# A change to a kernel

A Trainium2 kernel in raw Bass. Each change is traced through the code before it is run; then its result is given, and at the end why.

## The inputs

The reference program's inputs, by name, type and shape:

~~~text
x: float32 [6250, 256]
src: int32 [206250]
dst: int32 [206250]
L0_gnn_W: float32 [256, 256]
L0_gnn_att_src: float32 [4, 64]
L0_gnn_att_dst: float32 [4, 64]
L0_gnn_bias: float32 [256]
L0_ffn_ln_w: float32 [256]
L0_ffn_ln_b: float32 [256]
L0_ffn_W: float32 [256, 256]
L0_ffn_b: float32 [256]
~~~

## The kernel

This version passes the check below. Parts that the changes do not touch are left out, as marked.

~~~python
import concourse.bass as bass
from concourse import mybir
from contextlib import ExitStack
F32 = mybir.dt.float32
I32 = mybir.dt.int32
U32 = mybir.dt.uint32
ALU = mybir.AluOpType
ACT = mybir.ActivationFunctionType
AX = mybir.AxisListType
N, C, H, HID = 6250, 256, 4, 64
E_IN = 206250
P = 128
NT = -(-N // P)
NX = NT + NT % 2
TAIL = N - (NT - 1) * P
NODES = NX * P
ZROW = NT * P
ROW = C + H
T = 8
BE = P * T
NB = -(-E_IN // BE)
EPAD = NB * BE
STEPS = NB - 1 + NT
R = 5
assert STEPS % R == 0
LAG = 3
EL = 125
assert E_IN % EL == 0
EC = E_IN // EL
NEG = -1.0e30
SLOPE = 0.2
EPS = 1e-5
ITERS = 30
CH = 2
NC = NX // CH
U = 5
assert NC % U == 0
HS = 100.0
class Chain:
    def __init__(self, eng, sem, done=0):
        self.eng, self.sem, self.base, self.n, self.reg = eng, sem, done, 0, 0
    def add(self, ins):
        self.n += 1
        return ins.then_inc(self.sem, 1)
    def wait(self):
        self.eng.wait_ge(self.sem, self.reg + (self.base + self.n))
def turns(eng, count, body, chain=None):
    start = chain.n if chain else 0
    body(0)
    if chain:
        per = chain.n - start
        chain.base, chain.n = chain.base + chain.n, 0
    with eng.Fori(1, count) as i:
        if chain:
            chain.reg = (i - 1) * per
        body(i)
    if chain:
        assert chain.n == per
        chain.base, chain.n, chain.reg = chain.base + per * (count - 1), 0, 0
def wait_count(eng, sem, count):
    if isinstance(count, int) and count <= 0:
        return
    eng.wait_ge(sem, count)
def build(nc, x, src, dst, gW, att_src, att_dst, gbias, ln_w, ln_b, fW, fb, out):
    srcp = nc.dram_tensor("srcp", (EPAD,), U32).ap()
    dstp = nc.dram_tensor("dstp", (EPAD + 8,), F32).ap()
    haug = nc.dram_tensor("haug", (NODES, ROW), F32).ap()
    anode = nc.dram_tensor("anode", (NODES, H), F32).ap()
    agg = nc.dram_tensor("agg", (NT * P, ROW), F32).ap()
    with ExitStack() as ctx:
        sb = lambda name, shape, dt=F32: ctx.enter_context(nc.sbuf_tensor(name, shape, dt))
        sem = lambda name: ctx.enter_context(nc.semaphore(name))
        res = dict(
            X=sb("X", [P, NX, C]),
            ident=sb("ident", [P, P]),
            iota_k=sb("iota_k", [P, STEPS]),
            is_last_lane=sb("is_last_lane", [P, T]),
            head_reset=sb("head_reset", [P, T]),
# ... lines 79 to 84 left out
            base_k=sb("base_k", [P, STEPS]),
            first_k=sb("first_k", [P, STEPS]),
            keep_k=sb("keep_k", [P, STEPS]),
            tab_i=sb("tab_i", [1, 3, STEPS], I32),
            WT=sb("WT", [P, 2, C]),
# ... lines 90 to 96 left out
def prepare(nc, sem, res, x, src, dst, gW, att_src, att_dst, gbias, ln_w, ln_b, fW, fb,
            srcp, dstp, haug, anode):
    X, ident, iota_k, mv, rstd, nmr, ve = (res[n] for n in ("X", "ident", "iota_k", "mv", "rstd", "nmr", "ve"))
    bst, half_neg, is_last_lane, head_reset = (res[n] for n in ("bst", "half_neg", "is_last_lane", "head_reset"))
    base_k, first_k, keep_k, tab_i = (res[n] for n in ("base_k", "first_k", "keep_k", "tab_i"))
    WT, b100, gbb = res["WT"], res["b100"], res["gbb"]
    MB = NB - 1 - P
    with ExitStack() as ctx:
        sb = lambda name, shape, dt=F32: ctx.enter_context(nc.sbuf_tensor(name, shape, dt))
        pb = lambda name: ctx.enter_context(nc.psum_tensor(name, [P, 512], F32))
# ... lines 107 to 122 left out
        W = sb("W", [P, 2, C + 2 * H])
# ... lines 124 to 162 left out
        TURN = 2
# ... lines 164 to 211 left out
            def _(pool):
                ch = Chain(pool, s_pprep)
                nc.gpsimd.memset(X[:, NT - 1:NX, :], 0.0)
                nc.gpsimd.memset(padsrc[:, :], 0)
                ch.add(nc.gpsimd.memset(padrow[:, :], 8191.0))
                ch.wait()
                nc.gpsimd.memset(padrow[:, 0:1], -1.0).then_inc(s_pads, 1)
                nc.gpsimd.iota(iota_i[:, :], pattern=[[1, STEPS]], base=0, channel_multiplier=0)
                nc.gpsimd.iota(part_i[:, :], pattern=[[0, 1]], base=0, channel_multiplier=1)
                nc.gpsimd.iota(lane_i[:, :], pattern=[[1, T]], base=0, channel_multiplier=T).then_inc(s_iota, 1)
                nc.gpsimd.memset(ones[:, :], 1.0).then_inc(s_ones, 1)
                ch.add(nc.gpsimd.memset(half_neg[:, :], -0.5))
                ch.wait()
                pool.wait_ge(s_stats, 1)
                ch.add(nc.gpsimd.tensor_tensor(rstd[:, :], ve[:, :], half_neg[:, :], ALU.pow))
                ch.wait()
                ch.add(nc.gpsimd.tensor_tensor(nmr[:, :], rstd[:, :], mv[:, :, 0], ALU.mult))
                ch.wait()
                nc.gpsimd.tensor_scalar(nmr[:, :], nmr[:, :], -1.0, None, ALU.mult).then_inc(s_rstd, 1)
# ... lines 231 to 350 left out
def attend(nc, sem, res, srcp, dstp, haug, anode, agg):
    ident, iota_k, is_last_lane, head_reset = (res[n] for n in ("ident", "iota_k", "is_last_lane", "head_reset"))
    base_k, first_k, keep_k, tab_i = (res[n] for n in ("base_k", "first_k", "keep_k", "tab_i"))
    with ExitStack() as ctx:
        sb = lambda name, shape, dt=F32: ctx.enter_context(nc.sbuf_tensor(name, shape, dt))
        pb = lambda name: ctx.enter_context(nc.psum_tensor(name, [P, 512], F32))
        idx = sb("idx", [P, R, T], U32)
        dw = sb("dw", [P, R, T + 2])
        selfr = sb("selfr", [P, R, ROW])
        an = sb("an", [P, R, H])
        G = sb("G", [P, R, T, ROW])
        acc = sb("acc", [P, R, ROW])
        neq = sb("neq", [P, T + 1])
        ff = sb("ff", [P, T])
        tr = sb("tr", [P, 2 * H])
        rel = sb("rel", [P, T])
        fadd = sb("fadd", [P, H, T])
        onehot = sb("onehot", [P, T, P])
        onehotT = sb("onehotT", [P, T, P])
        sv = sb("sv", [P, H, T])
        seg = sb("seg", [P, H, T])
        ffT = sb("ffT", [H, P])
        run = sb("run", [H, P + 1])
        ent = sb("ent", [P, H, T])
        full = sb("full", [P, H, T])
        lastmax = sb("lastmax", [P, T, H + 1])
        absent = sb("absent", [P, 1])
        mx = sb("mx", [P, 2, H])
        zz = sb("zz", [P, 2, H])
        nodev = sb("nodev", [P, 3, H])
        dal = sb("dal", [P, H])
        alpha = sb("alpha", [P, H])
        scaled = sb("scaled", [P, ROW])
        ez = sb("ez", [P, T, H])
        el = sb("el", [P, T, H])
        ps_ot = [pb(f"ps_ot{i}") for i in range(2)]
        ps_tr = pb("ps_tr")
        ps_in = pb("ps_in")
        ps_mn = pb("ps_mn")
        ps_ex = pb("ps_ex")
        ps_sum = [pb(f"ps_sum{i}") for i in range(2)]
        TH = T // 2
        LOADS = 5
        s_ld = [sem(f"s_ld{u}") for u in range(R)]
        s_g = [sem(f"s_g{u}") for u in range(R)]
        s_st = [sem(f"s_st{u}") for u in range(R)]
        s_onehot = sem("s_onehot")
        s_ot = sem("s_ot")
        s_otc = sem("s_otc")
        s_tr = sem("s_tr")
        s_trT = sem("s_trT")
        s_ffT = sem("s_ffT")
        s_run = sem("s_run")
        s_enter = sem("s_enter")
        s_lastmax = sem("s_lastmax")
        s_mn = sem("s_mn")
        s_nodev = sem("s_nodev")
        s_ex = sem("s_ex")
        s_dal = sem("s_dal")
        s_alpha = sem("s_alpha")
        s_el = sem("s_el")
        s_w = sem("s_w")
        s_msg = sem("s_msg")
        s_sum = sem("s_sum")
        s_acc = sem("s_acc")
        s_datt = sem("s_datt")
        s_patt = sem("s_patt")
        TURNS = STEPS // R
        with nc.Block() as block:
            @block.sync
            def _(sp):
                def load(i, u):
                    k = i * R + u
                    wait_count(sp, s_acc, k + 1 - R)
                    sp.nop(nofuse=True)
                    eb = sp.value_load(tab_i[0:1, 0, bass.ds(k, 1)], min_val=0, max_val=EPAD - BE)
# ... lines 427 to 434 left out
                def store(i, u):
                    k = i * R + u
                    sp.wait_ge(s_acc, k + 1)
                    sp.nop(nofuse=True)
                    if u:
                        sp.wait_ge(s_st[u - 1], (i + 1) * 16)
                    else:
                        wait_count(sp, s_st[R - 1], i * 16)
                    sp.nop(nofuse=True)
                    nb = sp.value_load(tab_i[0:1, 1, bass.ds(k, 1)], min_val=0, max_val=(NT - 1) * P)
                    sp.dma_start(agg[bass.ds(nb, P), :], acc[:, u, :]).then_inc(s_st[u], 16)
                def traffic(i):
                    for u in range(R):
                        load(i, u)
                        if u >= LAG:
                            store(i, u - LAG)
                        elif not isinstance(i, int):
                            store(i - 1, u - LAG + R)
                turns(sp, TURNS, traffic)
                for u in range(R - LAG, R):
                    store(TURNS - 1, u)
                for u in range(R):
                    sp.wait_ge(s_st[u], TURNS * 16)
            @block.gpsimd
            def _(pool):
                def gather(i):
                    for u in range(R):
                        pool.wait_ge(s_ld[u], (i + 1) * (16 * LOADS))
                        pool.nop(nofuse=True)
                        for t in range(T):
                            pool.indirect_dma_start(
                                out=G[:, u, t, :], out_offset=None, in_=haug[:, :],
                                in_offset=bass.IndirectOffsetOnAxis(ap=idx[:, u, t:t + 1], axis=0),
                            ).then_inc(s_g[u], 16)
                turns(pool, TURNS, gather)
            @block.scalar
            def _(act):
                def weights(i):
                    for u in range(R):
                        k = i * R + u
                        act.wait_ge(s_ot, k + 1)
                        for b in range(2):
                            last = nc.scalar.activation(onehotT[:, b * TH:(b + 1) * TH, :],
                                                        ps_ot[b][:, :].rearrange("p (t e) -> p t e", e=P), ACT.Copy)
                        last.then_inc(s_otc, 1)
                        act.wait_ge(s_trT, k + 1)
                        nc.scalar.activation(ffT[:, :], ps_tr[0:H, P:2 * P], ACT.Copy).then_inc(s_ffT, 1)
                        act.wait_ge(s_dal, k + 1)
                        nc.scalar.activation(alpha[:, :], dal[:, :], ACT.Exp).then_inc(s_alpha, 1)
                        act.wait_ge(s_el, k + 1)
                        nc.scalar.activation(G[:, u, :, C:ROW], el[:, :, :], ACT.Exp).then_inc(s_w, 1)
                turns(act, TURNS, weights)
            @block.vector
            def _(dve):
# ... lines 489 to 491 left out
                v.memset(mx[:, :, :], 0.0)
                ch.add(v.memset(acc[:, R - 1, :], 0.0))
                ch.wait()
                def step(i):
                    for u in range(R):
                        k = i * R + u
                        col = bass.ds(k, 1)
                        prev = (u - 1) % R
                        dve.wait_ge(s_ld[u], (i + 1) * (16 * LOADS))
                        v.tensor_tensor(neq[:, :], dw[:, u, 1:T + 2], dw[:, u, 0:T + 1], ALU.not_equal)
                        v.tensor_scalar(ff[:, :], dw[:, u, 1:T + 1], dw[:, u, 0:1], NEG, ALU.not_equal, ALU.mult)
                        v.tensor_scalar(tr[:, H:2 * H], dw[:, u, T:T + 1].to_broadcast([P, H]), dw[:, u, 0:1], NEG,
                                        ALU.not_equal, ALU.mult)
                        v.tensor_scalar(rel[:, :], dw[:, u, 1:T + 1], base_k[:, col], None, ALU.subtract)
                        v.tensor_copy(nodev[:, 2, :], an[:, u, :])
                        v.scalar_tensor_tensor(out=mx[:, 0, :], in0=mx[:, 1, :], scalar=keep_k[:, col],
                                               in1=selfr[:, u, C:ROW], op0=ALU.mult, op1=ALU.add)
                        v.scalar_tensor_tensor(out=scaled[:, 0:C], in0=acc[:, prev, 0:C], scalar=keep_k[:, col],
                                               in1=selfr[:, u, 0:C], op0=ALU.mult, op1=ALU.add)
                        ch.add(v.tensor_scalar(scaled[:, C:ROW], acc[:, prev, C:ROW], keep_k[:, col],
                                               first_k[:, col], ALU.mult, ALU.add))
                        ch.wait()
                        v.scalar_tensor_tensor(out=fadd[:, :, :], in0=neq[:, 0:T].unsqueeze(1).to_broadcast([P, H, T]),
                                               scalar=NEG, in1=head_reset[:, :].unsqueeze(1).to_broadcast([P, H, T]),
                                               op0=ALU.mult, op1=ALU.add)
                        v.tensor_tensor(lastmax[:, :, H], neq[:, 1:T + 1], is_last_lane[:, :], ALU.max)
                        v.tensor_tensor(onehot[:, :, :], rel[:, :].unsqueeze(2).to_broadcast([P, T, P]),
                                        iota_k[:, 0:P].unsqueeze(1).to_broadcast([P, T, P]),
                                        ALU.is_equal).then_inc(s_onehot, 1)
                        dve.wait_ge(s_g[u], (i + 1) * (16 * T))
                        ch.add(v.tensor_copy(sv[:, :, :], G[:, u, :, C:ROW].rearrange("p t h -> p h t")))
                        ch.wait()
                        ch.add(v.tensor_tensor_scan(seg[:, :, :].rearrange("p h t -> p (h t)"),
                                                    fadd[:, :, :].rearrange("p h t -> p (h t)"),
                                                    sv[:, :, :].rearrange("p h t -> p (h t)"), NEG, ALU.add, ALU.max))
                        ch.wait()
                        v.tensor_copy(tr[:, 0:H], seg[:, :, T - 1]).then_inc(s_tr, 1)
                        dve.wait_ge(s_ffT, k + 1)
                        v.tensor_tensor_scan(run[:, 1:P + 1], ffT[:, :], ps_tr[0:H, 0:P], NEG,
                                             ALU.add, ALU.max).then_inc(s_run, 1)
                        dve.wait_ge(s_enter, k + 1)
                        ch.add(v.tensor_tensor(ent[:, :, :], ff[:, :].unsqueeze(1).to_broadcast([P, H, T]),
                                               ps_in[:, 0:H].unsqueeze(2).to_broadcast([P, H, T]), ALU.add))
                        ch.wait()
                        ch.add(v.tensor_tensor(full[:, :, :], seg[:, :, :], ent[:, :, :], ALU.max))
                        ch.wait()
                        v.tensor_tensor(lastmax[:, :, 0:H], full[:, :, :].rearrange("p h t -> p t h"),
                                        lastmax[:, :, H].unsqueeze(2).to_broadcast([P, T, H]),
                                        ALU.mult).then_inc(s_lastmax, 1)
                        dve.wait_ge(s_mn, k + 1)
                        ch.add(v.tensor_scalar(absent[:, :], ps_mn[:, H:H + 1], -1.0, -NEG, ALU.add, ALU.mult))
                        ch.wait()
                        ch.add(v.scalar_tensor_tensor(out=mx[:, 1, :], in0=ps_mn[:, 0:H], scalar=absent[:, :],
                                                      in1=mx[:, 0, :], op0=ALU.add, op1=ALU.max))
                        ch.wait()
                        ch.add(v.tensor_tensor(zz[:, :, :], mx[:, :, :],
                                               nodev[:, 2, :].unsqueeze(1).to_broadcast([P, 2, H]), ALU.add))
                        ch.wait()
                        v.scalar_tensor_tensor(out=nodev[:, 0:2, :], in0=zz[:, :, :], scalar=SLOPE, in1=zz[:, :, :],
                                               op0=ALU.mult, op1=ALU.max).then_inc(s_nodev, 1)
                        dve.wait_ge(s_nodev, k + 1)
                        v.tensor_tensor(dal[:, :], nodev[:, 0, :], nodev[:, 1, :], ALU.subtract).then_inc(s_dal, 1)
                        dve.wait_ge(s_alpha, k + 1)
                        v.tensor_tensor(scaled[:, 0:C].rearrange("p (h f) -> p h f", h=H),
                                        scaled[:, 0:C].rearrange("p (h f) -> p h f", h=H),
                                        alpha[:, :].unsqueeze(2).to_broadcast([P, H, HID]), ALU.mult)
                        ch.add(v.tensor_tensor(scaled[:, C:ROW], scaled[:, C:ROW], alpha[:, :], ALU.mult))
                        dve.wait_ge(s_ex, k + 1)
                        exv = ps_ex[:, 0:T * 2 * H].rearrange("p (t j h) -> p t j h", t=T, j=2)
                        ch.add(v.tensor_tensor(ez[:, :, :], G[:, u, :, C:ROW], exv[:, :, 1, :], ALU.add))
                        ch.wait()
                        ch.add(v.scalar_tensor_tensor(out=el[:, :, :], in0=ez[:, :, :], scalar=SLOPE, in1=ez[:, :, :],
                                                      op0=ALU.mult, op1=ALU.max))
                        ch.wait()
                        ch.add(v.tensor_tensor(ez[:, :, :], el[:, :, :], exv[:, :, 0, :], ALU.subtract))
                        ch.wait()
                        v.tensor_scalar(el[:, :, :], ez[:, :, :], 0.0, None, ALU.min).then_inc(s_el, 1)
                        dve.wait_ge(s_w, k + 1)
                        for b in range(2):
                            gh = G[:, u, b * TH:(b + 1) * TH, 0:C].rearrange("p t (h f) -> p t h f", h=H)
                            v.tensor_tensor(gh, gh, G[:, u, b * TH:(b + 1) * TH, C:ROW].unsqueeze(3)
                                            .to_broadcast([P, TH, H, HID]), ALU.mult).then_inc(s_msg, 1)
                        dve.wait_ge(s_sum, k + 1)
                        wait_count(dve, s_st[u], i * 16)
                        v.tensor_tensor(acc[:, u, :], scaled[:, :], ps_sum[u % 2][:, 0:ROW], ALU.add).then_inc(s_acc, 1)
                        dve.wait_ge(s_acc, k + 1)
                turns(dve, TURNS, step, ch)
            @block.tensor
            def _(pe):
                mm, xp = nc.tensor.matmul, nc.tensor.transpose
                def products(i):
                    for u in range(R):
                        k = i * R + u
                        pe.wait_ge(s_onehot, k + 1)
                        for t in range(T):
                            last = xp(ps_ot[t // TH][:, (t % TH) * P:(t % TH + 1) * P], onehot[:, t, :], ident[:, :])
                        last.then_inc(s_ot, 1)
                        pe.wait_ge(s_tr, k + 1)
                        xp(ps_tr[0:H, 0:P], tr[:, 0:H], ident[:, :])
                        xp(ps_tr[0:H, P:2 * P], tr[:, H:2 * H], ident[:, :]).then_inc(s_trT, 1)
                        pe.wait_ge(s_run, k + 1)
                        mm(ps_in[:, 0:H], run[:, 0:P], ident[0:H, 0:H], start=True, stop=True).then_inc(s_enter, 1)
                        pe.wait_ge(s_lastmax, k + 1)
                        for t in range(T):
                            last = mm(ps_mn[:, 0:H + 1], onehot[:, t, :], lastmax[:, t, :], start=(t == 0), stop=(t == T - 1))
                        last.then_inc(s_mn, 1)
                        pe.wait_ge(s_otc, k + 1)
                        pe.wait_ge(s_nodev, k + 1)
                        for t in range(T):
                            last = mm(ps_ex[:, t * 2 * H:(t + 1) * 2 * H], onehotT[:, t, :],
                                      nodev[:, 1:3, :].rearrange("p j h -> p (j h)"), start=True, stop=True)
                        last.then_inc(s_ex, 1)
                        for t in range(T):
                            if t % TH == 0:
                                pe.wait_ge(s_msg, 2 * k + (t // TH + 1))
                            last = mm(ps_sum[u % 2][:, 0:ROW], onehot[:, t, :], G[:, u, t, :], start=(t == 0), stop=(t == T - 1))
                        last.then_inc(s_sum, 1)
                turns(pe, TURNS, products)
def scan_ffn(nc, sem, res, agg, out):
    X, ident, mv, rstd, nmr, ve, bst, half_neg = (res[n] for n in ("X", "ident", "mv", "rstd", "nmr", "ve", "bst", "half_neg"))
    WT, b100, gbb = res["WT"], res["b100"], res["gbb"]
    QT = 7
    assert NT % QT == 0
    with ExitStack() as ctx:
        sb = lambda name, shape, dt=F32: ctx.enter_context(nc.sbuf_tensor(name, shape, dt))
        pb = lambda name: ctx.enter_context(nc.psum_tensor(name, [P, 512], F32))
# ... lines 618 to 630 left out
        XB = [0, 1, 2, 0, 1]
        XD = [2, 2, 5, 3, 3]
# ... lines 633 to 650 left out
        TURNS = NC // U
        ALL = ITERS * NC
# ... lines 653 to 662 left out
        with nc.Block() as block:
            @block.sync
            def _(sp):
                for b in range(NT // QT):
                    rows = agg[b * QT * P:(b + 1) * QT * P, :]
                    sp.dma_start(Hs[:, b * QT:(b + 1) * QT, :], rows[:, 0:C].rearrange("(t p) c -> p t c", p=P)).then_inc(s_agg, 16)
                sp.dma_start(den[:, :, :], agg[:, C:ROW].rearrange("(t p) h -> p t h", p=P)).then_inc(s_den, 16)
                sp.wait_ge(s_fin, 1)
                sp.dma_start(out[0:(NT - 1) * P, :].rearrange("(t p) c -> p t c", p=P), X[:, 0:NT - 1, :]).then_inc(s_out, 16)
                sp.dma_start(out[(NT - 1) * P:N, :], X[0:TAIL, NT - 1, :]).then_inc(s_out, 16)
                sp.wait_ge(s_out, 32)
# ... lines 674 to 723 left out
            def _(dve):
# ... lines 725 to 784 left out
                LEAD = 3
# ... lines 786 to 832 left out
def kernel(x, src, dst, L0_gnn_W, L0_gnn_att_src, L0_gnn_att_dst, L0_gnn_bias,
# ... lines 834 to 845 left out
    args = [nc.dram_tensor(n, a.shape, mybir.dt.from_np(a.dtype), kind="ExternalInput").ap() for n, a in arrays.items()]
    out = nc.dram_tensor("out", (N, C), F32, kind="ExternalOutput").ap()
# ... lines 848 to 850 left out
~~~

## The check

Each version is built for the chip and then run in the instruction-level simulator with its race detector on. The run must end, and the outputs must be finite and agree with the reference within bounds. A version can fail by a data race, a semaphore race, a deadlock, NaN or inf, wrong values, a read of memory that it has not written, or a refusal by the build. The simulator fills memory that was never written with NaN and refuses most reads of bytes that still belong to an earlier tile.

## Change 1, to the kernel above

~~~diff
--- before.py
+++ after.py
@@ -23,7 +23,7 @@
 STEPS = NB - 1 + NT
 R = 5
 assert STEPS % R == 0
-LAG = 3
+LAG = R
 EL = 125
 assert E_IN % EL == 0
 EC = E_IN // EL
@@ -44,19 +44,20 @@
         return ins.then_inc(self.sem, 1)
     def wait(self):
         self.eng.wait_ge(self.sem, self.reg + (self.base + self.n))
-def turns(eng, count, body, chain=None):
-    start = chain.n if chain else 0
-    body(0)
+def turns(eng, count, body, chain=None, written=1):
+    for i in range(written):
+        start = chain.n if chain else 0
+        body(i)
     if chain:
         per = chain.n - start
         chain.base, chain.n = chain.base + chain.n, 0
-    with eng.Fori(1, count) as i:
+    with eng.Fori(written, count) as i:
         if chain:
-            chain.reg = (i - 1) * per
+            chain.reg = (i - written) * per
         body(i)
     if chain:
         assert chain.n == per
-        chain.base, chain.n, chain.reg = chain.base + per * (count - 1), 0, 0
+        chain.base, chain.n, chain.reg = chain.base + per * (count - written), 0, 0
 def wait_count(eng, sem, count):
     if isinstance(count, int) and count <= 0:
         return
@@ -351,50 +352,58 @@
 def attend(nc, sem, res, srcp, dstp, haug, anode, agg):
     ident, iota_k, is_last_lane, head_reset = (res[n] for n in ("ident", "iota_k", "is_last_lane", "head_reset"))
     base_k, first_k, keep_k, tab_i = (res[n] for n in ("base_k", "first_k", "keep_k", "tab_i"))
+    BF16 = mybir.dt.bfloat16
     with ExitStack() as ctx:
         sb = lambda name, shape, dt=F32: ctx.enter_context(nc.sbuf_tensor(name, shape, dt))
-        pb = lambda name: ctx.enter_context(nc.psum_tensor(name, [P, 512], F32))
+        pb = lambda name, w=512, dt=F32: ctx.enter_context(nc.psum_tensor(name, [P, w], dt))
         idx = sb("idx", [P, R, T], U32)
         dw = sb("dw", [P, R, T + 2])
         selfr = sb("selfr", [P, R, ROW])
         an = sb("an", [P, R, H])
         G = sb("G", [P, R, T, ROW])
         acc = sb("acc", [P, R, ROW])
-        neq = sb("neq", [P, T + 1])
-        ff = sb("ff", [P, T])
-        tr = sb("tr", [P, 2 * H])
-        rel = sb("rel", [P, T])
-        fadd = sb("fadd", [P, H, T])
-        onehot = sb("onehot", [P, T, P])
-        onehotT = sb("onehotT", [P, T, P])
-        sv = sb("sv", [P, H, T])
-        seg = sb("seg", [P, H, T])
+        neq = sb("neq", [P, R, T + 1])
+        ff = sb("ff", [P, R, T])
+        tr = sb("tr", [P, R, 2 * H])
+        rel = sb("rel", [P, R, T])
+        fadd = sb("fadd", [P, R, H * T])
+        onehot_b = sb("onehot_b", [P, R, T, P], BF16)
+        onehot = sb("onehot", [P, R, T, P])
+        onehotT = sb("onehotT", [P, R, T, P])
+        ident_b = sb("ident_b", [P, P], BF16)
+        sv = sb("sv", [P, R, H * T])
+        seg = sb("seg", [P, R, H * T])
         ffT = sb("ffT", [H, P])
         run = sb("run", [H, P + 1])
-        ent = sb("ent", [P, H, T])
-        full = sb("full", [P, H, T])
-        lastmax = sb("lastmax", [P, T, H + 1])
-        absent = sb("absent", [P, 1])
-        mx = sb("mx", [P, 2, H])
-        zz = sb("zz", [P, 2, H])
-        nodev = sb("nodev", [P, 3, H])
-        dal = sb("dal", [P, H])
-        alpha = sb("alpha", [P, H])
-        scaled = sb("scaled", [P, ROW])
-        ez = sb("ez", [P, T, H])
-        el = sb("el", [P, T, H])
-        ps_ot = [pb(f"ps_ot{i}") for i in range(2)]
+        ent = sb("ent", [P, R, H, T])
+        full = sb("full", [P, R, H, T])
+        lastmax = sb("lastmax", [P, R, T, H + 1])
+        absent = sb("absent", [P, R])
+        mx = sb("mx", [P, R, 2, H])
+        zz = sb("zz", [P, R, 2, H])
+        nodev = sb("nodev", [P, R, 3, H])
+        dal = sb("dal", [P, R, H])
+        alpha = sb("alpha", [P, R, H])
+        scaled = sb("scaled", [P, R, ROW])
+        ez = sb("ez", [P, R, T, H])
+        lz = sb("lz", [P, R, T, H])
+        el = sb("el", [P, R, T, H])
+        TH = T // 2
+        ps_ot = [pb(f"ps_ot{i}", TH * P, BF16) for i in range(2)]
         ps_tr = pb("ps_tr")
         ps_in = pb("ps_in")
         ps_mn = pb("ps_mn")
         ps_ex = pb("ps_ex")
-        ps_sum = [pb(f"ps_sum{i}") for i in range(2)]
-        TH = T // 2
+        SB = 2
+        ps_sum = [pb(f"ps_sum{i}") for i in range(SB)]
+        SD = [(u - max(v for v in range(u - R, u) if (v % R) % SB == u % SB)) for u in range(R)]
         LOADS = 5
         s_ld = [sem(f"s_ld{u}") for u in range(R)]
         s_g = [sem(f"s_g{u}") for u in range(R)]
         s_st = [sem(f"s_st{u}") for u in range(R)]
+        s_identb = sem("s_identb")
         s_onehot = sem("s_onehot")
+        s_onehotf = sem("s_onehotf")
         s_ot = sem("s_ot")
         s_otc = sem("s_otc")
         s_tr = sem("s_tr")
@@ -414,8 +423,25 @@
         s_sum = sem("s_sum")
         s_acc = sem("s_acc")
         s_datt = sem("s_datt")
-        s_patt = sem("s_patt")
         TURNS = STEPS // R
+        def back(i, u, lag):
+            if u >= lag:
+                return i, u - lag
+            return (i - 1, u - lag + R) if not (isinstance(i, int) and i == 0) else None
+        def schedule(stages):
+            def body(i):
+                for u in range(R):
+                    for stage, lag in stages:
+                        at = back(i, u, lag)
+                        if at:
+                            stage(*at)
+            return body
+        def drain(stages, first=0):
+            for extra in range(max(lag for _, lag in stages)):
+                for stage, lag in stages:
+                    if lag > extra:
+                        k = STEPS + extra - lag
+                        stage(k // R, k % R)
         with nc.Block() as block:
             @block.sync
             def _(sp):
@@ -443,170 +469,210 @@
                     sp.nop(nofuse=True)
                     nb = sp.value_load(tab_i[0:1, 1, bass.ds(k, 1)], min_val=0, max_val=(NT - 1) * P)
                     sp.dma_start(agg[bass.ds(nb, P), :], acc[:, u, :]).then_inc(s_st[u], 16)
-                def traffic(i):
-                    for u in range(R):
-                        load(i, u)
-                        if u >= LAG:
-                            store(i, u - LAG)
-                        elif not isinstance(i, int):
-                            store(i - 1, u - LAG + R)
-                turns(sp, TURNS, traffic)
-                for u in range(R - LAG, R):
-                    store(TURNS - 1, u)
+                stages = [(load, 0), (store, LAG)]
+                turns(sp, TURNS, schedule(stages), written=2)
+                drain(stages)
                 for u in range(R):
                     sp.wait_ge(s_st[u], TURNS * 16)
             @block.gpsimd
             def _(pool):
-                def gather(i):
-                    for u in range(R):
-                        pool.wait_ge(s_ld[u], (i + 1) * (16 * LOADS))
-                        pool.nop(nofuse=True)
-                        for t in range(T):
-                            pool.indirect_dma_start(
-                                out=G[:, u, t, :], out_offset=None, in_=haug[:, :],
-                                in_offset=bass.IndirectOffsetOnAxis(ap=idx[:, u, t:t + 1], axis=0),
-                            ).then_inc(s_g[u], 16)
-                turns(pool, TURNS, gather)
+                def gather(i, u):
+                    pool.wait_ge(s_ld[u], (i + 1) * (16 * LOADS))
+                    pool.nop(nofuse=True)
+                    for t in range(T):
+                        pool.indirect_dma_start(
+                            out=G[:, u, t, :], out_offset=None, in_=haug[:, :],
+                            in_offset=bass.IndirectOffsetOnAxis(ap=idx[:, u, t:t + 1], axis=0),
+                        ).then_inc(s_g[u], 16)
+                turns(pool, TURNS, schedule([(gather, 0)]))
             @block.scalar
             def _(act):
-                def weights(i):
-                    for u in range(R):
-                        k = i * R + u
-                        act.wait_ge(s_ot, k + 1)
-                        for b in range(2):
-                            last = nc.scalar.activation(onehotT[:, b * TH:(b + 1) * TH, :],
-                                                        ps_ot[b][:, :].rearrange("p (t e) -> p t e", e=P), ACT.Copy)
-                        last.then_inc(s_otc, 1)
-                        act.wait_ge(s_trT, k + 1)
-                        nc.scalar.activation(ffT[:, :], ps_tr[0:H, P:2 * P], ACT.Copy).then_inc(s_ffT, 1)
-                        act.wait_ge(s_dal, k + 1)
-                        nc.scalar.activation(alpha[:, :], dal[:, :], ACT.Exp).then_inc(s_alpha, 1)
-                        act.wait_ge(s_el, k + 1)
-                        nc.scalar.activation(G[:, u, :, C:ROW], el[:, :, :], ACT.Exp).then_inc(s_w, 1)
-                turns(act, TURNS, weights)
+                def flags(i, u):
+                    act.wait_ge(s_trT, i * R + (u + 1))
+                    nc.scalar.activation(ffT[:, :], ps_tr[0:H, P:2 * P], ACT.Copy).then_inc(s_ffT, 1)
+                def onehots(i, u):
+                    k = i * R + u
+                    act.wait_ge(s_onehot, k + 1)
+                    nc.scalar.activation(onehot[:, u, :, :], onehot_b[:, u, :, :], ACT.Copy).then_inc(s_onehotf, 1)
+                    act.wait_ge(s_ot, k + 1)
+                    for b in range(2):
+                        last = nc.scalar.activation(onehotT[:, u, b * TH:(b + 1) * TH, :],
+                                                    ps_ot[b][:, :].rearrange("p (t e) -> p t e", e=P), ACT.Copy)
+                    last.then_inc(s_otc, 1)
+                def rescale(i, u):
+                    act.wait_ge(s_dal, i * R + (u + 1))
+                    nc.scalar.activation(alpha[:, u, :], dal[:, u, :], ACT.Exp).then_inc(s_alpha, 1)
+                def weights(i, u):
+                    act.wait_ge(s_el, i * R + (u + 1))
+                    nc.scalar.activation(G[:, u, :, C:ROW], el[:, u, :, :], ACT.Exp).then_inc(s_w, 1)
+                stages = [(flags, 1), (onehots, 0), (rescale, 2), (weights, 2)]
+                turns(act, TURNS, schedule(stages), written=2)
+                drain(stages)
             @block.vector
             def _(dve):
                 ch = Chain(dve, s_datt)
                 v = nc.vector
                 v.memset(run[:, :], NEG)
-                v.memset(mx[:, :, :], 0.0)
+                v.memset(mx[:, R - 1, :, :], 0.0)
+                v.tensor_copy(ident_b[:, :], ident[:, :]).then_inc(s_identb, 1)
                 ch.add(v.memset(acc[:, R - 1, :], 0.0))
                 ch.wait()
-                def step(i):
-                    for u in range(R):
-                        k = i * R + u
-                        col = bass.ds(k, 1)
-                        prev = (u - 1) % R
-                        dve.wait_ge(s_ld[u], (i + 1) * (16 * LOADS))
-                        v.tensor_tensor(neq[:, :], dw[:, u, 1:T + 2], dw[:, u, 0:T + 1], ALU.not_equal)
-                        v.tensor_scalar(ff[:, :], dw[:, u, 1:T + 1], dw[:, u, 0:1], NEG, ALU.not_equal, ALU.mult)
-                        v.tensor_scalar(tr[:, H:2 * H], dw[:, u, T:T + 1].to_broadcast([P, H]), dw[:, u, 0:1], NEG,
-                                        ALU.not_equal, ALU.mult)
-                        v.tensor_scalar(rel[:, :], dw[:, u, 1:T + 1], base_k[:, col], None, ALU.subtract)
-                        v.tensor_copy(nodev[:, 2, :], an[:, u, :])
-                        v.scalar_tensor_tensor(out=mx[:, 0, :], in0=mx[:, 1, :], scalar=keep_k[:, col],
-                                               in1=selfr[:, u, C:ROW], op0=ALU.mult, op1=ALU.add)
-                        v.scalar_tensor_tensor(out=scaled[:, 0:C], in0=acc[:, prev, 0:C], scalar=keep_k[:, col],
-                                               in1=selfr[:, u, 0:C], op0=ALU.mult, op1=ALU.add)
-                        ch.add(v.tensor_scalar(scaled[:, C:ROW], acc[:, prev, C:ROW], keep_k[:, col],
-                                               first_k[:, col], ALU.mult, ALU.add))
-                        ch.wait()
-                        v.scalar_tensor_tensor(out=fadd[:, :, :], in0=neq[:, 0:T].unsqueeze(1).to_broadcast([P, H, T]),
-                                               scalar=NEG, in1=head_reset[:, :].unsqueeze(1).to_broadcast([P, H, T]),
-                                               op0=ALU.mult, op1=ALU.add)
-                        v.tensor_tensor(lastmax[:, :, H], neq[:, 1:T + 1], is_last_lane[:, :], ALU.max)
-                        v.tensor_tensor(onehot[:, :, :], rel[:, :].unsqueeze(2).to_broadcast([P, T, P]),
-                                        iota_k[:, 0:P].unsqueeze(1).to_broadcast([P, T, P]),
-                                        ALU.is_equal).then_inc(s_onehot, 1)
-                        dve.wait_ge(s_g[u], (i + 1) * (16 * T))
-                        ch.add(v.tensor_copy(sv[:, :, :], G[:, u, :, C:ROW].rearrange("p t h -> p h t")))
-                        ch.wait()
-                        ch.add(v.tensor_tensor_scan(seg[:, :, :].rearrange("p h t -> p (h t)"),
-                                                    fadd[:, :, :].rearrange("p h t -> p (h t)"),
-                                                    sv[:, :, :].rearrange("p h t -> p (h t)"), NEG, ALU.add, ALU.max))
-                        ch.wait()
-                        v.tensor_copy(tr[:, 0:H], seg[:, :, T - 1]).then_inc(s_tr, 1)
-                        dve.wait_ge(s_ffT, k + 1)
-                        v.tensor_tensor_scan(run[:, 1:P + 1], ffT[:, :], ps_tr[0:H, 0:P], NEG,
-                                             ALU.add, ALU.max).then_inc(s_run, 1)
-                        dve.wait_ge(s_enter, k + 1)
-                        ch.add(v.tensor_tensor(ent[:, :, :], ff[:, :].unsqueeze(1).to_broadcast([P, H, T]),
-                                               ps_in[:, 0:H].unsqueeze(2).to_broadcast([P, H, T]), ALU.add))
-                        ch.wait()
-                        ch.add(v.tensor_tensor(full[:, :, :], seg[:, :, :], ent[:, :, :], ALU.max))
-                        ch.wait()
-                        v.tensor_tensor(lastmax[:, :, 0:H], full[:, :, :].rearrange("p h t -> p t h"),
-                                        lastmax[:, :, H].unsqueeze(2).to_broadcast([P, T, H]),
-                                        ALU.mult).then_inc(s_lastmax, 1)
-                        dve.wait_ge(s_mn, k + 1)
-                        ch.add(v.tensor_scalar(absent[:, :], ps_mn[:, H:H + 1], -1.0, -NEG, ALU.add, ALU.mult))
-                        ch.wait()
-                        ch.add(v.scalar_tensor_tensor(out=mx[:, 1, :], in0=ps_mn[:, 0:H], scalar=absent[:, :],
-                                                      in1=mx[:, 0, :], op0=ALU.add, op1=ALU.max))
-                        ch.wait()
-                        ch.add(v.tensor_tensor(zz[:, :, :], mx[:, :, :],
-                                               nodev[:, 2, :].unsqueeze(1).to_broadcast([P, 2, H]), ALU.add))
-                        ch.wait()
-                        v.scalar_tensor_tensor(out=nodev[:, 0:2, :], in0=zz[:, :, :], scalar=SLOPE, in1=zz[:, :, :],
-                                               op0=ALU.mult, op1=ALU.max).then_inc(s_nodev, 1)
-                        dve.wait_ge(s_nodev, k + 1)
-                        v.tensor_tensor(dal[:, :], nodev[:, 0, :], nodev[:, 1, :], ALU.subtract).then_inc(s_dal, 1)
-                        dve.wait_ge(s_alpha, k + 1)
-                        v.tensor_tensor(scaled[:, 0:C].rearrange("p (h f) -> p h f", h=H),
-                                        scaled[:, 0:C].rearrange("p (h f) -> p h f", h=H),
-                                        alpha[:, :].unsqueeze(2).to_broadcast([P, H, HID]), ALU.mult)
-                        ch.add(v.tensor_tensor(scaled[:, C:ROW], scaled[:, C:ROW], alpha[:, :], ALU.mult))
-                        dve.wait_ge(s_ex, k + 1)
-                        exv = ps_ex[:, 0:T * 2 * H].rearrange("p (t j h) -> p t j h", t=T, j=2)
-                        ch.add(v.tensor_tensor(ez[:, :, :], G[:, u, :, C:ROW], exv[:, :, 1, :], ALU.add))
-                        ch.wait()
-                        ch.add(v.scalar_tensor_tensor(out=el[:, :, :], in0=ez[:, :, :], scalar=SLOPE, in1=ez[:, :, :],
-                                                      op0=ALU.mult, op1=ALU.max))
-                        ch.wait()
-                        ch.add(v.tensor_tensor(ez[:, :, :], el[:, :, :], exv[:, :, 0, :], ALU.subtract))
-                        ch.wait()
-                        v.tensor_scalar(el[:, :, :], ez[:, :, :], 0.0, None, ALU.min).then_inc(s_el, 1)
-                        dve.wait_ge(s_w, k + 1)
-                        for b in range(2):
-                            gh = G[:, u, b * TH:(b + 1) * TH, 0:C].rearrange("p t (h f) -> p t h f", h=H)
-                            v.tensor_tensor(gh, gh, G[:, u, b * TH:(b + 1) * TH, C:ROW].unsqueeze(3)
-                                            .to_broadcast([P, TH, H, HID]), ALU.mult).then_inc(s_msg, 1)
-                        dve.wait_ge(s_sum, k + 1)
-                        wait_count(dve, s_st[u], i * 16)
-                        v.tensor_tensor(acc[:, u, :], scaled[:, :], ps_sum[u % 2][:, 0:ROW], ALU.add).then_inc(s_acc, 1)
-                        dve.wait_ge(s_acc, k + 1)
-                turns(dve, TURNS, step, ch)
+                def one_hots(i, u):
+                    k = i * R + u
+                    dve.wait_ge(s_ld[u], (i + 1) * (16 * LOADS))
+                    ch.add(v.tensor_scalar(rel[:, u, :], dw[:, u, 1:T + 1], base_k[:, bass.ds(k, 1)], None, ALU.subtract))
+                    v.tensor_tensor(neq[:, u, :], dw[:, u, 1:T + 2], dw[:, u, 0:T + 1], ALU.not_equal)
+                    ch.add(v.tensor_scalar(ff[:, u, :], dw[:, u, 1:T + 1], dw[:, u, 0:1], NEG, ALU.not_equal, ALU.mult))
+                    v.tensor_scalar(tr[:, u, H:2 * H], dw[:, u, T:T + 1].to_broadcast([P, H]), dw[:, u, 0:1], NEG,
+                                    ALU.not_equal, ALU.mult)
+                    ch.wait()
+                    v.tensor_tensor(onehot_b[:, u, :, :], rel[:, u, :].unsqueeze(2).to_broadcast([P, T, P]),
+                                    iota_k[:, 0:P].unsqueeze(1).to_broadcast([P, T, P]),
+                                    ALU.is_equal).then_inc(s_onehot, 1)
+                    v.scalar_tensor_tensor(out=fadd[:, u, :].rearrange("p (h t) -> p h t", h=H),
+                                           in0=neq[:, u, 0:T].unsqueeze(1).to_broadcast([P, H, T]),
+                                           scalar=NEG, in1=head_reset[:, :].unsqueeze(1).to_broadcast([P, H, T]),
+                                           op0=ALU.mult, op1=ALU.add)
+                    ch.add(v.tensor_tensor(lastmax[:, u, :, H], neq[:, u, 1:T + 1], is_last_lane[:, :], ALU.max))
+                def segment_max(i, u):
+                    dve.wait_ge(s_g[u], (i + 1) * (16 * T))
+                    ch.add(v.tensor_copy(sv[:, u, :].rearrange("p (h t) -> p h t", h=H),
+                                         G[:, u, :, C:ROW].rearrange("p t h -> p h t")))
+                    ch.wait()
+                    ch.add(v.tensor_tensor_scan(seg[:, u, :], fadd[:, u, :], sv[:, u, :], NEG, ALU.add, ALU.max))
+                    ch.wait()
+                    v.tensor_copy(tr[:, u, 0:H], seg[:, u, :].rearrange("p (h t) -> p h t", h=H)[:, :, T - 1]).then_inc(s_tr, 1)
+                def over_partitions(i, u):
+                    dve.wait_ge(s_ffT, i * R + (u + 1))
+                    v.tensor_tensor_scan(run[:, 1:P + 1], ffT[:, :], ps_tr[0:H, 0:P], NEG,
+                                         ALU.add, ALU.max).then_inc(s_run, 1)
+                def segment_ends(i, u):
+                    dve.wait_ge(s_enter, i * R + (u + 1))
+                    ch.add(v.tensor_tensor(ent[:, u, :, :], ff[:, u, :].unsqueeze(1).to_broadcast([P, H, T]),
+                                           ps_in[:, 0:H].unsqueeze(2).to_broadcast([P, H, T]), ALU.add))
+                    ch.wait()
+                    ch.add(v.tensor_tensor(full[:, u, :, :], seg[:, u, :].rearrange("p (h t) -> p h t", h=H),
+                                           ent[:, u, :, :], ALU.max))
+                    ch.wait()
+                    v.tensor_tensor(lastmax[:, u, :, 0:H], full[:, u, :, :].rearrange("p h t -> p t h"),
+                                    lastmax[:, u, :, H].unsqueeze(2).to_broadcast([P, T, H]),
+                                    ALU.mult).then_inc(s_lastmax, 1)
+                def node_max(i, u):
+                    k = i * R + u
+                    prev = (u - 1) % R
+                    dve.wait_ge(s_mn, k + 1)
+                    ch.add(v.tensor_scalar(absent[:, u:u + 1], ps_mn[:, H:H + 1], -1.0, -NEG, ALU.add, ALU.mult))
+                    ch.add(v.scalar_tensor_tensor(out=mx[:, u, 0, :], in0=mx[:, prev, 1, :], scalar=keep_k[:, bass.ds(k, 1)],
+                                                  in1=selfr[:, u, C:ROW], op0=ALU.mult, op1=ALU.add))
+                    v.tensor_copy(nodev[:, u, 2, :], an[:, u, :])
+                    ch.wait()
+                    ch.add(v.scalar_tensor_tensor(out=mx[:, u, 1, :], in0=ps_mn[:, 0:H], scalar=absent[:, u:u + 1],
+                                                  in1=mx[:, u, 0, :], op0=ALU.add, op1=ALU.max))
+                    ch.wait()
+                    ch.add(v.tensor_tensor(zz[:, u, :, :], mx[:, u, :, :],
+                                           an[:, u, :].unsqueeze(1).to_broadcast([P, 2, H]), ALU.add))
+                    ch.wait()
+                    v.scalar_tensor_tensor(out=nodev[:, u, 0:2, :], in0=zz[:, u, :, :], scalar=SLOPE, in1=zz[:, u, :, :],
+                                           op0=ALU.mult, op1=ALU.max).then_inc(s_nodev, 1)
+                    dve.wait_ge(s_nodev, k + 1)
+                    v.tensor_tensor(dal[:, u, :], nodev[:, u, 0, :], nodev[:, u, 1, :], ALU.subtract).then_inc(s_dal, 1)
+                def logits(i, u):
+                    dve.wait_ge(s_ex, i * R + (u + 1))
+                    exv = ps_ex[:, 0:T * 2 * H].rearrange("p (t j h) -> p t j h", t=T, j=2)
+                    ch.add(v.tensor_tensor(ez[:, u, :, :], G[:, u, :, C:ROW], exv[:, :, 1, :], ALU.add))
+                    ch.wait()
+                    ch.add(v.scalar_tensor_tensor(out=lz[:, u, :, :], in0=ez[:, u, :, :], scalar=SLOPE, in1=ez[:, u, :, :],
+                                                  op0=ALU.mult, op1=ALU.max))
+                    ch.wait()
+                    ch.add(v.tensor_tensor(ez[:, u, :, :], lz[:, u, :, :], exv[:, :, 0, :], ALU.subtract))
+                    ch.wait()
+                    v.tensor_scalar(el[:, u, :, :], ez[:, u, :, :], 0.0, None, ALU.min).then_inc(s_el, 1)
+                def messages(b):
+                    def half(i, u):
+                        dve.wait_ge(s_w, i * R + (u + 1))
+                        gh = G[:, u, b * TH:(b + 1) * TH, 0:C].rearrange("p t (h f) -> p t h f", h=H)
+                        v.tensor_tensor(gh, gh, G[:, u, b * TH:(b + 1) * TH, C:ROW].unsqueeze(3)
+                                        .to_broadcast([P, TH, H, HID]), ALU.mult).then_inc(s_msg, 1)
+                    return half
+                def rescaled(i, u):
+                    k = i * R + u
+                    prev = (u - 1) % R
+                    keep, first = keep_k[:, bass.ds(k, 1)], first_k[:, bass.ds(k, 1)]
+                    wait_count(dve, s_acc, k)
+                    v.scalar_tensor_tensor(out=scaled[:, u, 0:C], in0=acc[:, prev, 0:C], scalar=keep,
+                                           in1=selfr[:, u, 0:C], op0=ALU.mult, op1=ALU.add)
+                    ch.add(v.tensor_scalar(scaled[:, u, C:ROW], acc[:, prev, C:ROW], keep, first, ALU.mult, ALU.add))
+                    dve.wait_ge(s_alpha, k + 1)
+                    dve.nop(nofuse=True)
+                    ch.wait()
+                    v.tensor_tensor(scaled[:, u, 0:C].rearrange("p (h f) -> p h f", h=H),
+                                    scaled[:, u, 0:C].rearrange("p (h f) -> p h f", h=H),
+                                    alpha[:, u, :].unsqueeze(2).to_broadcast([P, H, HID]), ALU.mult)
+                    ch.add(v.tensor_tensor(scaled[:, u, C:ROW], scaled[:, u, C:ROW], alpha[:, u, :], ALU.mult))
+                def running_sums(i, u):
+                    k = i * R + u
+                    dve.wait_ge(s_sum, k + 1)
+                    wait_count(dve, s_st[u], i * 16)
+                    v.tensor_tensor(acc[:, u, :], scaled[:, u, :], ps_sum[u % SB][:, 0:ROW], ALU.add).then_inc(s_acc, 1)
+                stages = [(segment_max, 1), (segment_ends, 2), (running_sums, 4), (messages(0), 3),
+                          (over_partitions, 1), (one_hots, 0), (node_max, 2), (messages(1), 3), (rescaled, 3), (logits, 2)]
+                turns(dve, TURNS, schedule(stages), ch, written=2)
+                drain(stages)
             @block.tensor
             def _(pe):
                 mm, xp = nc.tensor.matmul, nc.tensor.transpose
-                def products(i):
-                    for u in range(R):
+                def transposed_onehots(i, u):
+                    k = i * R + u
+                    pe.wait_ge(s_onehot, k + 1)
+                    wait_count(pe, s_otc, k)
+                    for t in range(T):
+                        last = xp(ps_ot[t // TH][:, (t % TH) * P:(t % TH + 1) * P], onehot_b[:, u, t, :], ident_b[:, :])
+                    last.then_inc(s_ot, 1)
+                def last_values(i, u):
+                    k = i * R + u
+                    pe.wait_ge(s_tr, k + 1)
+                    wait_count(pe, s_run, k)
+                    xp(ps_tr[0:H, 0:P], tr[:, u, 0:H], ident[:, :])
+                    xp(ps_tr[0:H, P:2 * P], tr[:, u, H:2 * H], ident[:, :]).then_inc(s_trT, 1)
+                def entering(i, u):
+                    k = i * R + u
+                    pe.wait_ge(s_run, k + 1)
+                    wait_count(pe, s_lastmax, k)
+                    mm(ps_in[:, 0:H], run[:, 0:P], ident[0:H, 0:H], start=True, stop=True).then_inc(s_enter, 1)
+                def block_max(i, u):
+                    k = i * R + u
+                    pe.wait_ge(s_onehotf, k + 1)
+                    pe.wait_ge(s_lastmax, k + 1)
+                    wait_count(pe, s_nodev, k)
+                    for t in range(T):
+                        last = mm(ps_mn[:, 0:H + 1], onehot[:, u, t, :], lastmax[:, u, t, :], start=(t == 0), stop=(t == T - 1))
+                    last.then_inc(s_mn, 1)
+                def at_edges(i, u):
+                    k = i * R + u
+                    pe.wait_ge(s_otc, k + 1)
+                    pe.wait_ge(s_nodev, k + 1)
+                    wait_count(pe, s_el, k)
+                    for t in range(T):
+                        last = mm(ps_ex[:, t * 2 * H:(t + 1) * 2 * H], onehotT[:, u, t, :],
+                                  nodev[:, u, 1:3, :].rearrange("p j h -> p (j h)"), start=True, stop=True)
+                    last.then_inc(s_ex, 1)
+                def sums(b):
+                    def half(i, u):
                         k = i * R + u
-                        pe.wait_ge(s_onehot, k + 1)
-                        for t in range(T):
-                            last = xp(ps_ot[t // TH][:, (t % TH) * P:(t % TH + 1) * P], onehot[:, t, :], ident[:, :])
-                        last.then_inc(s_ot, 1)
-                        pe.wait_ge(s_tr, k + 1)
-                        xp(ps_tr[0:H, 0:P], tr[:, 0:H], ident[:, :])
-                        xp(ps_tr[0:H, P:2 * P], tr[:, H:2 * H], ident[:, :]).then_inc(s_trT, 1)
-                        pe.wait_ge(s_run, k + 1)
-                        mm(ps_in[:, 0:H], run[:, 0:P], ident[0:H, 0:H], start=True, stop=True).then_inc(s_enter, 1)
-                        pe.wait_ge(s_lastmax, k + 1)
-                        for t in range(T):
-                            last = mm(ps_mn[:, 0:H + 1], onehot[:, t, :], lastmax[:, t, :], start=(t == 0), stop=(t == T - 1))
-                        last.then_inc(s_mn, 1)
-                        pe.wait_ge(s_otc, k + 1)
-                        pe.wait_ge(s_nodev, k + 1)
-                        for t in range(T):
-                            last = mm(ps_ex[:, t * 2 * H:(t + 1) * 2 * H], onehotT[:, t, :],
-                                      nodev[:, 1:3, :].rearrange("p j h -> p (j h)"), start=True, stop=True)
-                        last.then_inc(s_ex, 1)
-                        for t in range(T):
-                            if t % TH == 0:
-                                pe.wait_ge(s_msg, 2 * k + (t // TH + 1))
-                            last = mm(ps_sum[u % 2][:, 0:ROW], onehot[:, t, :], G[:, u, t, :], start=(t == 0), stop=(t == T - 1))
-                        last.then_inc(s_sum, 1)
-                turns(pe, TURNS, products)
+                        if b == 0:
+                            wait_count(pe, s_acc, k + 1 - SD[u])
+                        pe.wait_ge(s_msg, 2 * k + (b + 1))
+                        for t in range(b * TH, (b + 1) * TH):
+                            last = mm(ps_sum[u % SB][:, 0:ROW], onehot[:, u, t, :], G[:, u, t, :],
+                                      start=(t == 0), stop=(t == T - 1))
+                        if b:
+                            last.then_inc(s_sum, 1)
+                    return half
+                pe.wait_ge(s_identb, 1)
+                stages = [(last_values, 1), (block_max, 2), (sums(0), 3), (entering, 1), (transposed_onehots, 0),
+                          (at_edges, 2), (sums(1), 3)]
+                turns(pe, TURNS, schedule(stages), written=2)
+                drain(stages)
 def scan_ffn(nc, sem, res, agg, out):
     X, ident, mv, rstd, nmr, ve, bst, half_neg = (res[n] for n in ("X", "ident", "mv", "rstd", "nmr", "ve", "bst", "half_neg"))
     WT, b100, gbb = res["WT"], res["b100"], res["gbb"]
~~~

### Trace

1. Hunks in order.
- `LAG = R`: the store lags its load by 5 steps.
- `turns(..., written=1)`: several Python trips before the hardware loop; `chain.reg = (i - written) * per`.
- Buffers: most working tiles gain an `R` dimension. `onehot_b`, `ident_b` (bf16) and `lz` are new, and `ps_ot` becomes bf16 [P,512].
- `SB`, `SD`, `s_identb`, `s_onehotf` are new; `s_patt` is gone.
- `back`, `schedule`, `drain` are new.
- sync, gpsimd: the bodies go through `schedule`.
- scalar: `flags` 1, `onehots` 0, `rescale` 2, `weights` 2.
- vector: ten stages, lags 0 to 4. The closing `dve.wait_ge(s_acc, k + 1)` after the sum is dropped.
- tensor: seven stages with new back-waits on `s_otc, s_run, s_lastmax, s_nodev, s_el, s_acc`.

2. Constants. NB = 202, STEPS = 201 + 49 = 250, TURNS = 50. With `written=2`, trips 0 and 1 are in Python and trips 2 to 49 in the loop. `back(0,0,1)` gives None; `back(1,0,1)` gives (0,4). Trip 1 is a full trip, so `per` is taken from a complete one. After the two trips `base` holds all increments so far, `reg` is 0 at i = 2, and the end adds 48 * per. The chain counts close.

3. Does the lag-5 store deadlock? In slot j, sync does `load(j)`, which needs `s_acc >= j-4`, then `store(j-5)`. The vector queue in slot j-1 does `running_sums(j-5)`, so `one_hots(j)` gets its load. `running_sums(k)` needs `s_st[u] >= i*16`, which is store k-5, issued after `load(k)`, and `load(k)` needs only sum k-5. Closed. The sync drain issues stores 245 to 249 and then waits for 50*16 on each semaphore.

4. Cross-engine cycle in slot j? Vector `segment_max(j-1)` releases PE `last_values(j-1)`, and that releases `flags(j-1)`. `segment_ends(j-2)` needs `entering(j-2)` from PE slot j-1. `running_sums(j-4)` needs `sums(1)(j-4)`, also PE slot j-1. `messages(0)(j-3)` needs `weights(j-3)` of ACT slot j-1. `over_partitions(j-1)` needs `flags(j-1)`, first on ACT. `one_hots(j)` then frees `onehots(j)` and the transposes. `node_max(j-2)` needs `block_max(j-2)`, whose `s_lastmax` was given in `segment_ends(j-2)`. `logits(j-2)` needs `at_edges(j-2)`, after `s_nodev`. PE `sums(0)(j-3)` precedes `entering(j-1)` and needs only `messages(0)(j-3)` and at most sum j-4, both already behind it on the vector queue. No cycle.

5. Are PSUM banks overwritten while read? `SD`: u=0 gives 1 (u=4 shares bank 0), u=1 gives 3, u=2, 3 and 4 give 2. For k=5, `sums(0)` waits for `s_acc >= 5`, so step 4 has been read. For k=6 it waits for 4, so step 3 on bank 1 has been read. `ps_tr` is guarded by `wait_count(pe, s_run, k)`, as `s_run` follows `s_ffT`. `ps_in` is guarded by `s_lastmax`, `ps_mn` by `s_nodev`, `ps_ex` by `s_el`, `ps_ot` by `s_otc`. Each line closes its bank.

6. Bf16 transposes. The two `ps_ot` tensors hold 1024 bytes each. A bf16 transpose never accumulates, and nothing else in its bank does. Output steps are 1 with even runs on 4-byte starts, so the pair writes the Trainium skill describes (PSUM page) land correctly. ACT may read bf16 from PSUM. The values are 0 and 1, exact in bf16. `ident_b` is written before `s_identb`, and PE waits on it.

7. Reuse of slots after five steps. `load(k+5)` waits for sum k, which waited for `s_sum` of k, so PE is done with `onehot[u]`, `G[u]` and `lastmax[u]`. `one_hots(k+5)` waits on that load, and ACT `onehots(k+5)` waits on `s_onehot`. `run` is rewritten by `over_partitions(j-1)` after `segment_ends(j-2)` waited for `s_enter`. `ffT` is rewritten after `s_trT`, itself behind `s_run`. Closed.

8. First reads. `node_max(0)` reads `mx[:, 4, 1]`, set by the memset of `mx[:, R - 1]`; `rescaled(0)` reads `acc[:, 4]`, also memset, and `ch.wait()` follows both. `an`, `selfr` and `dw` come from loads. Nothing unwritten is found.

9. Space per partition: X 51200, G 41600, both f32 one-hots 40960, `onehot_b` 10240, `acc`, `selfr` and `scaled` 15600, tables about 7000. About 175 KB with visible extras, against roughly 208 KiB. Some resident tensors are in omitted lines, but the margin is large.

10. Same-engine reads after writes on the vector queue. The Trainium skill (VectorE page) states that the DRAIN does not make these safe without a semaphore, so each needs a wait. `fadd(k)` is read one slot later, after `ch.add(copy)` and `ch.wait()`. `seg`, `ent`, `full`, `mx`, `zz`, `ez` and `lz` each have a `ch.wait()` between. `nodev` has its `s_nodev` wait. `acc[prev]` has `wait_count(dve, s_acc, k)`.

11. What orders `scaled`? `rescaled(k)` ends with `v.tensor_tensor(scaled[:, u, 0:C]...)` and `ch.add(v.tensor_tensor(scaled[:, u, C:ROW]...))`, with no wait. `running_sums(k)`, a slot later, waits only for `s_sum` and `s_st[u]` and reads `scaled[:, u, :]`. In a middle slot, `logits(j-2)` runs after `rescaled(j-3)` and has three `ch.wait()` calls, covering both writes. Slot 3 has `rescaled(0)` then `logits(1)`, also covered. So steady state is covered only by a neighbour.

12. Does the neighbour exist in the drain? Max lag is 4, so `extra` runs 0 to 3.
- extra 1: lags above 1. `rescaled(248)`, then `logits(249)` with its waits. Covered.
- extra 2: lags above 2. `running_sums(248)`, `messages(0)(249)`, `messages(1)(249)`, `rescaled(249)`. `logits` has lag 2 and is absent.
- extra 3: `running_sums(249)` alone.

So the two multiplies into `scaled[:, 4, :]` are followed directly by the add that reads it. Does `s_sum >= 250` order them? `sums(1)(249)` waits for `s_msg >= 500`, incremented by `messages(1)(249)`, which is before `rescaled(249)`. PE never waits on anything later from the vector queue. `s_st[4] >= 49*16` is store 244, older still. The `ch.wait()` inside `rescaled(249)` precedes the multiplies. Nothing orders this read after the write, on any schedule.

13. Other drain seams. `segment_ends(249)` at extra 1 reads data waited for at extra 0. `rescaled(249)` reads `acc(248)` behind `s_acc >= 249`. The `scaled` pair is the only gap.

14. Weighing. Deadlock, bank reuse, first reads and operand rules close. One fault remains: the final `running_sums(249)` reads `scaled` right after the unwaited writes of `rescaled(249)`. The kernel waits on its own vector semaphores at every other such dependence, which fits a detector that demands it. The forecast is a data race reported at the end of the attention block.

Verdict before the run: it fails with a data race (chance of passing: 13 in 100).

### Result

The version failed with a data race.

~~~text
RaceCondition: Single-core race (core 0)
READ(scaled) without proper synchronization with prior op WRITE(scaled) which is DVE instruction #8252, but this READ is only synchronized with DVE instructions through #8251.
Prior Instruction I-3159 : DVE TensorTensor wait:S[s_datt]>=4000 out=[dt.float32@scaled_set+1040:[[1300, 128], [1, 256]]] in=[dt.float32@scaled_set+1040:[[1300, 128], [1, 256]], dt.float32@alpha_set+16:[[20, 128], [1, 4], [0, 64]]] op=AluOpType.mult 
Current Instruction I-3163 : DVE TensorTensor wait:S[s_st4]>=784 out=[dt.float32@acc_set+1040:[[1300, 128], [1, 260]]] in=[dt.float32@scaled_set+1040:[[1300, 128], [1, 260]], dt.float32@ps_sum0_set:[[512, 128], [1, 260]]] op=AluOpType.add  update:S[s_acc]++1
~~~

## Trying a fix

Step 12 found this fault. I-3159 (#8252) is the first multiply of `rescaled(249)`; element 1040 is slot 4. I-3163 is `running_sums(249)`, whose `s_st4` wait for 784 = 49*16 concerns store 244. A `ch.wait()` at the reader supplies order without relying on `logits`.

~~~diff
--- before.py
+++ after.py
@@ -612,4 +612,5 @@
                 def running_sums(i, u):
                     k = i * R + u
+                    ch.wait()
                     dve.wait_ge(s_sum, k + 1)
                     wait_count(dve, s_st[u], i * 16)
~~~

The last wait now asks for `s_datt` 4001: one memset plus 16 chained increments in each of 250 steps. The final one follows both multiplies, so their writes are covered. Every counted increment is earlier on the vector queue, so no cycle arises, and `per` is unchanged. The remaining risks are a third wait before one instruction, already used in `block_max`, and a fault in the output that the early stop hid. Both look small. Chance of passing: 88 in 100.

The patched version passed the check.

The run confirms the added `ch.wait()` for the simulator; the patched version was not run on a chip. It cures the fault: only before `running_sums(249)` is the wait for 4001 new order. Before each earlier sum, `segment_ends` or `logits` has already waited for the last chained increment, so no overlap in the printed stages is given up. A `ch.wait()` at the end of `rescaled` would also order the pair, but untried.

## Why change 1 failed

The rule is in the message and on the Trainium skill's VectorE page: queue order and DRAIN do not make a same-engine read after write safe. Before the change, the `ch.wait()` after the `ez` add came between the multiplies and the sum.

Chip harm is unclear (not run). One vector instruction separates the reported write from the read, which the page measured as enough. The C:ROW multiply directly precedes the add, but its four columns are read last.

The trace in hindsight. The forecast before the first run was right, and step 12 decided it by walking `drain` by `extra`. The message names only the drained step, which agrees with the cover that step 11 found in earlier slots. Step 9 did not count the resident tensors in left-out lines and relied on the margin. Step 6 left open how the two `ps_ot` tensors lie in banks. The patched version settles the deadlock, bank reuse, first-read and space doubts for the simulator.

To carry over. When a loop body is split into lagged stages, run the drain by hand and check that each same-engine read after write still has, between the two, a wait that covers the write, because the stage whose wait covered it may already have ended.
